# A change to a kernel

A Trainium2 kernel in raw Bass. Each change is traced through the code before it is run; then its result is given, and at the end why.

## The inputs

From the reference program:

~~~python
kernel_name = 'mk_gps_d2_gnn_r32_4f9cf1'
~~~

The reference program's inputs, by name, type and shape:

~~~text
x: float32 [3125, 256]
src: int32 [50000]
dst: int32 [50000]
edge_type_2: int32 [50000]
L0_gnn_W: float32 [3, 2, 256, 256]
L0_gnn_bias: float32 [3, 256]
L0_gnn_loop_w: float32 [3, 256, 256]
L0_gnn_ln_gamma: float32 [3, 256]
L0_gnn_ln_beta: float32 [3, 256]
L0_mix_kln_weight: float32 [8, 1, 32]
L0_mix_kln_bias: float32 [8, 1, 32]
L0_mix_vln_weight: float32 [8, 1, 32]
L0_mix_vln_bias: float32 [8, 1, 32]
L0_ffn_W_fx: float32 [256, 512]
L0_ffn_b_fx: float32 [512]
L0_ffn_W_x: float32 [256, 512]
L0_ffn_b_x: float32 [512]
L0_ffn_W_slice: float32 [64, 64]
L0_ffn_b_slice: float32 [64]
L0_ffn_W_q: float32 [64, 64]
L0_ffn_W_k: float32 [64, 64]
L0_ffn_W_v: float32 [64, 64]
L0_ffn_W_out: float32 [512, 256]
L0_ffn_b_out: float32 [256]
L0_ffn_temperature: float32 [1, 8, 1, 1]
L1_gnn_weight: float32 [256, 256]
L1_gnn_attn_l: float32 [4, 64]
L1_gnn_attn_r: float32 [4, 64]
L1_mix_w_norm1: float32 [256]
L1_mix_w_qkv: float32 [256, 768]
L1_mix_w_out: float32 [256, 256]
L1_mix_b_out: float32 [256]
L1_mix_w_norm2: float32 [256]
L1_ffn_gamma: float32 [256]
L1_ffn_beta: float32 [256]
L1_ffn_Wr: float32 [256, 8]
L1_ffn_br: float32 [8]
L1_ffn_W1: float32 [8, 256, 512]
L1_ffn_b1: float32 [8, 512]
L1_ffn_W2: float32 [8, 512, 256]
L1_ffn_b2: float32 [8, 256]
~~~

## The kernel

This version passes the check below. Parts that the changes do not touch are left out, as marked.

~~~python
from contextlib import ExitStack
import concourse.bass as bass
from concourse import mybir
ALU = mybir.AluOpType
ACT = mybir.ActivationFunctionType
AX = mybir.AxisListType
F32 = mybir.dt.float32
F16 = mybir.dt.float16
I32 = mybir.dt.int32
U32 = mybir.dt.uint32
N = 3125
D = 256
E = 50000
WIN = 25
P = N // WIN
RELS = 2
LAYERS = 3
EC = E // P
SLOT = 128
TILES = (E + WIN * (SLOT - 1)) // SLOT
RING = 16
HALF = RING // 2
TILES += -TILES % RING
HEADS = 8
HC = D // HEADS
SD = 64
INNER = HEADS * SD
GH, GD = 4, 64
EXPERTS, HID = 8, 512
# ... lines 30 to 33 left out
class Order:
    def __init__(self, engine, semaphore, tile=0, per=0):
        self.engine, self.semaphore, self.start, self.per, self.k = engine, semaphore, tile * per, per, 0
    def then(self, instruction):
        instruction.then_inc(self.semaphore, 1)
        self.k += 1
        self.engine.wait_ge(self.semaphore, self.start + self.k)
    def close(self):
        assert self.k == self.per, (self.k, self.per)
def wait_from(engine, semaphore, value):
# ... lines 44 to 63 stand in the diff
    def __init__(self, nc, A, out, keep):
        self.nc, self.A, self.out, self.keep = nc, A, out, keep
        self.X = self.sb(keep, "X", [P, WIN, D])
        self.ident = self.sb(keep, "ident", [128, 128])
        self.tri = self.sb(keep, "tri", [128, 128])
        self.ones = self.sb(keep, "ones", [128, 128])
        self.iota = self.sb(keep, "iota", [128, TILES], F16)
# ... lines 71 to 73 left out
        self.rstd = self.sb(keep, "rstd", [P, WIN])
        self.nmr = self.sb(keep, "nmr", [P, WIN])
        self.stats = self.sb(keep, "stats", [P, WIN, 6])
        self.fin = self.sb(keep, "fin", [P, 4, WIN])
        self.banks = [keep.enter_context(nc.psum_tensor(f"bank{i}", [128, 512], F32)) for i in range(8)]
        self.sems = []
    def sb(self, scope, name, shape, dt=F32):
        return scope.enter_context(self.nc.sbuf_tensor(name, shape, dt))
    def sem(self, *names):
        got = [self.nc.alloc_semaphore(name=n) for n in names]
        self.sems += got
        return got[0] if len(got) == 1 else got
# ... lines 86 to 89 left out
    def normalised(self, out, t):
        return self.nc.vector.tensor_scalar(out, self.X[:, t, :], col(self.rstd, t), col(self.nmr, t), ALU.mult, ALU.add)
    def finish_stats(self, order, var_ready, std_ready, base=0):
        v, fin = self.nc.vector, self.fin
        m0, s0, m1, s1 = (self.stats[:, :, i] for i in (1, 2, 4, 5))
        mean2, d, s, var = (fin[:, i, :] for i in range(4))
# ... lines 96 to 100 left out
        order.then(v.scalar_tensor_tensor(out=var, in0=s, scalar=1.0 / D, in1=d, op0=ALU.mult, op1=ALU.add))
# ... lines 102 to 109 left out
def row_bcast(vector, rows):
    return vector.unsqueeze(0).to_broadcast([rows, vector.shape[0]])
def load_stage(c):
    nc, A = c.nc, c.A
    x_landed, landed, order_s, var_ready, std_ready = c.sem("x_landed", "consts_landed", "load_order", "load_var", "load_std")
    with nc.Block() as block:
        @block.gpsimd
        def _(pool):
            pool.dma_start(c.X[:, :, :], A["x"].rearrange("(p t) d -> p t d", t=WIN)).then_inc(x_landed, 16)
        @block.sync
        def _(sp):
            pairs = [(c.ident, "c_ident"), (c.tri, "c_tri"), (c.iota, "c_iota"), (c.iota_f, "c_iota_f"),
                     (c.blocks, "c_blocks"), (c.heads, "c_heads")]
            for buffer, name in pairs:
                sp.dma_start(buffer[:, :], A[name]).then_inc(landed, 16)
            sp.wait_ge(landed, 16 * len(pairs))
# ... lines 126 to 136 left out
        def _(act):
            c.root(act, var_ready, std_ready)
def mix0_stage(c, mixer):
    nc, A = c.nc, c.A
    with ExitStack() as scope:
        def sb(*a):
            return c.sb(scope, *a)
# ... lines 144 to 150 left out
        landed, order_s, xc_ready, sq_ready, ss_ready, std_ready, z_ready, z_used, zeroed, g_ready = c.sem(
            *("mx_" + n for n in ("landed", "order", "xc_ready", "sq_ready", "ss_ready", "std_ready", "z_ready", "z_used", "zeroed", "g_ready")))
# ... lines 153 to 156 left out
            def _(sp):
                with nc.allow_non_contiguous_dma(reason="512 floats, once"):
                    for i, n in enumerate(("L0_mix_kln_weight", "L0_mix_kln_bias")):
                        sp.dma_start(kcol[:, :, i], A[n].rearrange("(a h) o e -> (h o e) a", a=2)).then_inc(landed, 16)
                for i, n in enumerate(("L0_mix_vln_weight", "L0_mix_vln_bias")):
                    sp.dma_start(vrow[:, i, :], row_bcast(A[n].rearrange("h o e -> (h o e)"), 128)).then_inc(landed, 16)
# ... lines 163 to 183 left out
                def step(t, b):
                    wait_from(dve, z_used, t - 1)
                    for k in range(2):
                        last = v.tensor_tensor(z[:, b, k, 0:128].rearrange("p (h e) -> p h e", e=HC),
                                               xc[:, t, k * 128:(k + 1) * 128].rearrange("p (h e) -> p h e", e=HC),
                                               rz[:, bass.ds(t * HEADS + 4 * k, 4)].unsqueeze(2).to_broadcast([P, 4, HC]), ALU.mult)
                        last.then_inc(z_ready, 1)
# ... lines 191 to 206 left out
            def _(act):
                act.wait_ge(xc_ready, 1)
                nc.scalar.activation(sq[:, :, :], xc[:, :, :], ACT.Square).then_inc(sq_ready, 1)
                act.wait_ge(ss_ready, 1)
                nc.scalar.activation(rz[:, :], rz[:, :], ACT.Sqrt).then_inc(std_ready, 1)
# ... lines 212 to 214 left out
                def step(t, b):
                    pe.wait_ge(z_ready, 2 * t + 2)
                    for k in range(2):
                        zk = z[:, b, k, :]
                        nc.tensor.matmul(c.banks[0][:, 129 * k:129 * k + 129], zk[:, 0:128], zk, start=False, stop=False, skip_group_check=True)
                        last = nc.tensor.matmul(c.banks[1][:, 128 * k:128 * k + 128], c.ones[0:P, :], zk[:, 0:128], start=False, stop=False, skip_group_check=True)
                    last.then_inc(z_used, 1)
# ... lines 222 to 224 left out
def sort_stage(c, slot_row, slot_dst, slot_win):
    nc, A = c.nc, c.A
    with ExitStack() as scope:
        def sb(name, shape, dt=F32):
            return c.sb(scope, "so_" + name, shape, dt)
        masks = sb("masks", [P, WIN, EC], F16)
        raw = sb("raw", [P, 3, EC], I32)
        win, row, rank, code_hi, code_lo, tmp, tile_of, row_of, zero = (
            sb(n, [P, EC])[:, :] for n in ("win", "row", "rank", "code_hi", "code_lo", "tmp", "tile_of", "row_of", "zero"))
        scans = sb("scans", [P, 2, EC])
        counts, ntile, base = sb("counts", [P, WIN]), sb("ntile", [P, WIN]), sb("base", [P, WIN])
        cum, own = sb("cum", [P, WIN + 1]), sb("own", [1, TILES])
        landed, order_s, counted, summed = c.sem("so_landed", "so_order", "so_counted", "so_summed")
        with nc.Block() as block:
            @block.sync
            def _(sp):
                for i, n in enumerate(("dst", "src", "edge_type_2")):
                    sp.dma_start(raw[:, i, :], A[n].rearrange("(p j) -> p j", j=EC)).then_inc(landed, 16)
            @block.vector
            def _(dve):
# ... lines 245 to 282 left out
                for w in range(WIN - 1):
                    order.then(v.scalar_tensor_tensor(out=own[:, :], in0=c.iota[0:1, :], scalar=cum[0:1, w + 1:w + 2], in1=own[:, :], op0=ALU.is_ge, op1=ALU.add))
                order.then(v.tensor_copy(slot_win[:, :], own[:, :]))
            @block.tensor
            def _(pe):
                pe.wait_ge(counted, WIN)
# ... lines 289 to 314 stand in the diff
                order.then(v.tensor_copy(lo, c.banks[1][:, 0:TILES]))
                order.then(v.tensor_scalar(mid, lo, 1.0 / 128, -63.5 / 128, ALU.mult, ALU.add))
                order.then(v.tensor_scalar(mid, mid, ROUND, ROUND, ALU.add, ALU.subtract))
                order.then(v.scalar_tensor_tensor(out=lo, in0=mid, scalar=-128.0, in1=lo, op0=ALU.mult, op1=ALU.add))
# ... lines 319 to 335 stand in the diff
    n_ = lambda name: f"me{layer}_{name}"
    with ExitStack() as scope:
# ... lines 338 to 350 stand in the diff
            def _(sp):
                for r in range(RELS):
# ... lines 353 to 359 stand in the diff
                    sp.wait_ge(y_ready, t + 1)
                    sp.dma_start(ty[:, :, t, :], y[:, b, :].rearrange("p (r d) -> p r d", r=RELS)).then_inc(y_stored[b], 16)
                over_tiles(sp, step)
                sp.wait_ge(y_stored[0], 16 * (WIN // 2 + 1))
                sp.wait_ge(y_stored[1], 16 * (WIN // 2))
            @block.vector
# ... lines 366 to 399 stand in the diff
                    c.root(act, var_ready, std_ready)
                def copy_t(t, b):
                    if not first:
                        act.wait_ge(n_ready, t + 1)
                        nc.scalar.activation(h[:, b, :], h[:, b, :], ACT.Relu).then_inc(h_ready, 1)
                    act.wait_ge(turned, t + 1)
                    wait_from(act, products, t - 1)
                    nc.scalar.activation(hT[:, b, :, :], c.banks[b][:, 0:256].rearrange("p (k n) -> p k n", k=2)[:, :, 0:P], ACT.Copy).then_inc(t_ready, 1)
                def copy_y(t, b):
                    act.wait_ge(products, t + 1)
# ... lines 410 to 416 stand in the diff
                    pe.wait_ge(h_ready, t + 1)
                    wait_from(pe, t_ready, t - 1)
                    for k in range(2):
                        last = nc.tensor.transpose(c.banks[b][:, k * 128:k * 128 + P], h[:, b, k * 128:(k + 1) * 128], c.ident[0:P, 0:P])
                    last.then_inc(turned, 1)
                def multiply(t, b):
                    pe.wait_ge(t_ready, t + 1)
                    wait_from(pe, y_ready, t - 1)
                    wait_from(pe, kept, t - 1)
                    for k in range(2):
# ... lines 427 to 442 stand in the diff
    with ExitStack() as scope:
        def sb(name, shape, dt=F32):
            return c.sb(scope, n_(name), shape, dt)
        index = sb("index", [128, 2, HALF], I32)
        got, hot = sb("got", [128, RING, D]), sb("hot", [128, 4, P])
        index_ready, released, summed, hot_ready, added, zeroed = c.sem(
            *(n_(n) for n in ("index_ready", "released", "summed", "hot_ready", "added", "zeroed")))
        gathered = [c.sem(n_(f"gathered{g}")) for g in range(RING)]
        with nc.Block() as block:
# ... lines 452 to 460 stand in the diff
                                                     bass.IndirectOffsetOnAxis(ap=index[:, k, g:g + 1], axis=0)).then_inc(gathered[k * HALF + g], 16)
                half(0, 0)
                half(HALF, 1)
# ... lines 464 to 469 stand in the diff
                    pe.wait_ge(hot_ready, s + g + 1)
                    wait_from(pe, added, s + g - 3)
                    pe.wait_ge(gathered[g], s + 16)
                    nc.tensor.matmul(c.banks[g % 4][0:P, 0:D], hot[:, g % 4, :], got[:, g, :], start=True, stop=True).then_inc(summed, 1)
                for g in range(RING):
# ... lines 475 to 484 left out
                def add(s, g):
                    w = dve.value_load(slot_win[0:1, bass.ds(s + g, 1)], min_val=0, max_val=WIN - 1)
                    dve.wait_ge(summed, s + g + 1)
                    wait_from(dve, added, s + g)
                    v.tensor_tensor(aggr[:, bass.ds(w, 1), :].rearrange("p o d -> p (o d)"), aggr[:, bass.ds(w, 1), :].rearrange("p o d -> p (o d)"),
                                    c.banks[g % 4][0:P, 0:D], ALU.add).then_inc(added, 1)
# ... lines 491 to 504 left out
    nc, A = c.nc, c.A
    with ExitStack() as scope:
        gamma, normed = c.sb(scope, "go_gamma", [P, D]), c.sb(scope, "go_normed", [P, 2, D])
        landed, order_s, var_ready, std_ready, x_order, var2_ready, std2_ready, added = c.sem(
            *("go_" + n for n in ("landed", "order", "var", "std", "x_order", "var2", "std2", "added")))
        with nc.Block() as block:
            @block.sync
            def _(sp):
                sp.dma_start(gamma[:, :], row_bcast(A["L0_gnn_ln_gamma"][LAYERS - 1], P)).then_inc(landed, 16)
# ... lines 514 to 537 left out
            def _(act):
                c.root(act, var_ready, std_ready)
                c.root(act, var2_ready, std2_ready)
STATS_STEPS = 8
def slice_stage(c):
    nc, A, banks = c.nc, c.A, c.banks
    with ExitStack() as scope:
        def sb(name, shape, dt=F32):
            return c.sb(scope, "sl_" + name, shape, dt)
# ... lines 547 to 587 left out
                def _(act):
                    for k in range(2):
                        act.wait_ge(turned, 4 * k + 4)
                        nc.scalar.activation(w_xT[:, :, k * 128:k * 128 + 128], banks[k][:, :].rearrange("p (a n) -> p a n", a=4), ACT.Copy).then_inc(copied, 1)
# ... lines 592 to 607 left out
        with ExitStack() as s1:
            def qb(name, shape, dt=F32):
                return c.sb(s1, "sla_" + name, shape, dt)
            h, hT = qb("h", [P, 2, D]), qb("hT", [128, 2, 2, P])
            e, w = qb("e", [P, 2, INNER]), qb("w", [P, 2, INNER])
            peak, total = qb("peak", [P, 2, HEADS]), qb("total", [P, 2, HEADS])
            order_s, h_ready, turned, t_ready, logits, e_ready, exped, r_ready, w_ready, w_kept, pooled = c.sem(
                *("sla_" + n for n in ("order", "h_ready", "turned", "t_ready", "logits", "e_ready", "exped", "r_ready", "w_ready", "w_kept", "pooled")))
            by_head = "p (h g) -> p h g"
            with nc.Block() as block:
                @block.vector
                def _(dve):
# ... lines 620 to 622 left out
                    def make_h(t, b):
                        wait_from(dve, pooled, t - 1)
                        c.normalised(h[:, b, :], t).then_inc(h_ready, 1)
                    def softmax(t, b):
# ... lines 627 to 629 left out
                        order.then(v.tensor_reduce(peak[:, b, :], p, AX.X, ALU.max))
                        wait_from(dve, w_ready, t - 1)
                        v.tensor_tensor(eb, p, peak[:, b, :].unsqueeze(2).to_broadcast([P, HEADS, SD]), ALU.subtract).then_inc(e_ready, 1)
# ... lines 633 to 639 stand in the diff
                        pool.wait_ge(r_ready, t + 1)
                        wait_from(pool, pooled, t - 1)
                        wait_from(pool, w_kept, t - 1)
                        nc.gpsimd.tensor_tensor(w[:, b, :].rearrange(by_head, h=HEADS), e[:, b, :].rearrange(by_head, h=HEADS),
                                                total[:, b, :].unsqueeze(2).to_broadcast([P, HEADS, SD]), ALU.mult).then_inc(w_ready, 1)
                    over_tiles(pool, weights)
                @block.scalar
                def _(act):
                    def copy_t(t, b):
                        act.wait_ge(turned, t + 1)
                        wait_from(act, logits, t - 1)
                        nc.scalar.activation(hT[:, b, :, :], banks[b][:, 0:256].rearrange("p (k n) -> p k n", k=2)[:, :, 0:P], ACT.Copy).then_inc(t_ready, 1)
                    def exp(t, b):
                        act.wait_ge(e_ready, t + 1)
# ... lines 654 to 660 stand in the diff
                        pe.wait_ge(h_ready, t + 1)
                        wait_from(pe, t_ready, t - 1)
# ... lines 663 to 670 left out
                    def pool_x(t, b):
                        pe.wait_ge(w_ready, t + 1)
                        for a in range(4):
                            wa = w[:, b, a * 128:(a + 1) * 128]
# ... lines 675 to 681 stand in the diff
            w_fx, b_fx = rb("w_fx", [128, 2, INNER]), rb("b_fx", [1, INNER])
# ... lines 683 to 692 left out
                def _(sp):
                    sp.dma_start(w_fx[:, :, :], A["L0_ffn_W_fx"].rearrange("(k p) n -> p k n", k=2)).then_inc(landed, 16)
                    sp.dma_start(b_fx[:, :], A["L0_ffn_b_fx"].unsqueeze(0)).then_inc(landed, 16)
                    for i, n in enumerate("qkv"):
                        sp.dma_start(w_qkv[:, i, :], A[f"L0_ffn_W_{n}"]).then_inc(landed, 16)
                    sp.dma_start(w_out[:, :, :], A["L0_ffn_W_out"].rearrange("(h c) n -> c h n", c=SD)).then_inc(landed, 16)
# ... lines 699 to 780 left out
        with ExitStack() as s3:
            w, wT = c.sb(s3, "slc_w", [P, 2, INNER]), c.sb(s3, "slc_wT", [128, 2, 4, P])
            order_s, w_ready, turned, t_ready, products, added, var_ready, std_ready = c.sem(
                *("slc_" + n for n in ("order", "w_ready", "turned", "t_ready", "products", "added", "var", "std")))
            with nc.Block() as block:
                @block.gpsimd
                def _(pool):
                    def stage(t, b):
                        wait_from(pool, turned, t - 1)
                        nc.gpsimd.tensor_copy(w[:, b, :], W[:, t, :]).then_inc(w_ready, 1)
                    over_tiles(pool, stage)
                @block.tensor
                def _(pe):
                    def turn(t, b):
# ... lines 795 to 799 left out
                    def multiply(t, b):
                        pe.wait_ge(t_ready, t + 1)
                        wait_from(pe, added, t - 1)
                        o = banks[2 + b][0:P, 0:D]
# ... lines 804 to 810 stand in the diff
                        act.wait_ge(turned, t + 1)
                        wait_from(act, products, t - 1)
                        nc.scalar.activation(wT[:, b, :, :], banks[b][:, :].rearrange("p (a n) -> p a n", a=4)[:, :, 0:P], ACT.Copy).then_inc(t_ready, 1)
                    over_tiles(act, copy_t)
# ... lines 815 to 817 left out
                    def add(t, b):
                        dve.wait_ge(products, t + 1)
                        nc.vector.tensor_tensor(c.X[:, t, :], c.X[:, t, :], banks[2 + b][0:P, 0:D], ALU.add).then_inc(added, 1)
                        dve.wait_ge(added, t + 1)
                        nc.vector.bn_stats(c.stats[:, t, :], c.X[:, t, :]).then_inc(order_s, 1)
# ... lines 823 to 827 left out
def attention_stage(c):
    nc, A, banks = c.nc, c.A, c.banks
    KV = 128 + 4
    with ExitStack() as scope:
        def sb(name, shape, dt=F32):
            return c.sb(scope, "at_" + name, shape, dt)
# ... lines 834 to 837 left out
        XTW = GD * GH + GH
# ... lines 839 to 844 left out
        with ExitStack() as s1:
# ... lines 846 to 859 left out
            with nc.Block() as block:
# ... lines 861 to 872 left out
                    def step(t, b):
                        sp.wait_ge(xt_ready, t + 1)
                        sp.dma_start(tx[:, t, :], xt[:, b, 0:XTW]).then_inc(stored[b], 16)
                        sp.dma_start(tl[:, t, :], xt[:, b, XTW:XTW + GH]).then_inc(stored[b], 16)
# ... lines 877 to 880 left out
                def _(dve):
# ... lines 882 to 897 left out
                    def make_h(t, b):
                        wait_from(dve, turned, t - 1)
                        c.normalised(h[:, b, :], t).then_inc(h_ready, 1)
                    def elu(t, b):
                        dve.wait_ge(products, t + 1)
                        wait_from(dve, kq_ready, 2 * t - 2)
                        r = col(rms, t)
# ... lines 905 to 911 stand in the diff
                        pool.wait_ge(exped, t + 1)
                        nc.gpsimd.tensor_tensor(Q[:, t, :], e[:, b, 0:D], m[:, b, 0:D], ALU.add).then_inc(kq_ready, 1)
                        wait_from(pool, summed, t - 1)
# ... lines 915 to 917 left out
                def _(act):
                    act.wait_ge(ms_ready, 1)
                    nc.scalar.activation(rms[:, :], rms[:, :], ACT.Sqrt).then_inc(rms_std, 1)
                    def copy_t(t, b):
# ... lines 922 to 924 left out
                    def spread(t, b):
                        act.wait_ge(products, t + 1)
                        wait_from(act, summed, t - 1)
                        nc.scalar.activation(v_[:, b, :, 0:128], banks[b][0:P, D:2 * D].rearrange("p (a n) -> p a n", a=2), ACT.Identity, scale=col(rms, t)).then_inc(v_ready, 1)
                        if not isinstance(t, int) or t >= 2:
                            act.wait_ge(stored[b], t * 16 - 16 * b)
# ... lines 931 to 937 stand in the diff
                    def head(t, b):
                        pe.wait_ge(h_ready, t + 1)
# ... lines 940 to 953 left out
                    def sums(t, b):
                        pe.wait_ge(kq_ready, 2 * t + 2)
                        pe.wait_ge(v_ready, t + 1)
                        for a in range(2):
# ... lines 958 to 964 stand in the diff
                return c.sb(s2, "atb_" + name, shape, dt)
            q, qT, z = rb("q", [P, 2, D]), rb("qT", [128, 2, 2, P]), rb("z", [P, 2, 2, 4])
            att, aT = rb("att", [P, 2, D]), rb("aT", [128, 2, 2, P])
            (kv_ready, q_ready, turned, t_ready, products, att_ready, turned2, t2_ready, products2, order_s, h_order, added, got_x, got_l) = c.sem(
                *("atb_" + n for n in ("kv_ready", "q_ready", "turned", "t_ready", "products", "att_ready", "turned2", "t2_ready", "products2",
                                       "order", "h_order", "added", "got_x", "got_l")))
            with nc.Block() as block:
                @block.gpsimd
                def _(pool):
                    def stage(t, b):
                        wait_from(pool, turned, t - 1)
                        nc.gpsimd.tensor_copy(q[:, b, :], Q[:, t, :]).then_inc(q_ready, 1)
# ... lines 977 to 983 left out
                def _(pe):
                    mm = nc.tensor.matmul
                    def turn(t, b):
# ... lines 987 to 996 left out
                    def out(t, b):
# ... lines 998 to 1005 left out
                        for k in range(2):
# ... lines 1007 to 1013 stand in the diff
                        act.wait_ge(turned, t + 1)
                        wait_from(act, products, t - 1)
                        nc.scalar.activation(qT[:, b, :, :], banks[b][:, 0:256].rearrange("p (k n) -> p k n", k=2)[:, :, 0:P], ACT.Copy).then_inc(t_ready, 1)
                    def copy_a(t, b):
# ... lines 1018 to 1024 stand in the diff
                    for a in range(2):
# ... lines 1026 to 1029 left out
                    def divide(t, b):
# ... lines 1031 to 1040 left out
                    def add(t, b):
                        order = Order(dve, h_order, t, 1)
                        order.then(c.normalised(H[:, t, :], t))
                        dve.wait_ge(products2, t + 1)
# ... lines 1045 to 1051 stand in the diff
            score, peak, msg, part = ub("score", [P, WIN, GH]), ub("peak", [P, WIN]), ub("msg", [P, WIN, GD]), ub("part", [P, WIN, GD])
            rs, w_n2, g = ub("rs", [P, WIN]), ub("w_n2", [P, D]), ub("g", [P, 2, D])
            scaled = ub("scaled", [P, 2, D])
            landed, order_s, s_ready, exped, ms_ready, rooted, scaled_ready, g_ready, g_used, x_order, added, var_ready, std_ready, rs_ready = c.sem(
# ... lines 1056 to 1058 left out
                def _(sp):
                    sp.dma_start(w_n2[:, :], row_bcast(A["L1_mix_w_norm2"], P)).then_inc(landed, 16)
# ... lines 1061 to 1099 left out
                def _(pool):
                    def scale(t, b):
                        pool.wait_ge(scaled_ready, t + 1)
                        wait_from(pool, added, t - 1)
                        nc.gpsimd.tensor_tensor(g[:, b, :], scaled[:, b, :], w_n2[:, :], ALU.mult).then_inc(g_ready, 1)
                    pool.wait_ge(landed, 16)
                    over_tiles(pool, scale)
# ... lines 1107 to 1112 left out
                    def scale(t, b):
                        wait_from(act, g_ready, t - 1)
                        nc.scalar.activation(scaled[:, b, :], H[:, t, :], ACT.Copy, scale=col(rs, t)).then_inc(scaled_ready, 1)
# ... lines 1116 to 1118 left out
def router(c, scope, XN, WF):
    nc, A, banks = c.nc, c.A, c.banks
    with ExitStack() as s1:
        def sb(name, shape, dt=F32):
            return c.sb(s1, "ro_" + name, shape, dt)
# ... lines 1124 to 1126 left out
        logit, top, index = sb("logit", [P, 2, EXPERTS]), sb("top", [P, 2, 8]), sb("index", [P, 2, 8], U32)
        tops, picks = sb("tops", [P, WIN, 2]), sb("picks", [P, WIN, 2])
        w1, w2, part = sb("w1", [P, WIN]), sb("w2", [P, WIN]), sb("part", [P, WIN, EXPERTS])
        (landed, order_s, h_ready, turned, t_ready, kept, logits, late_s, gap_ready, exped, passed) = c.sem(
            *("ro_" + n for n in ("landed", "order", "h_ready", "turned", "t_ready", "kept", "logits", "late", "gap", "exped", "passed")))
        with nc.Block() as block:
            @block.sync
            def _(sp):
                with nc.allow_non_contiguous_dma(reason="512 floats, once"):
                    for i, n in enumerate(("L1_ffn_gamma", "L1_ffn_beta")):
                        sp.dma_start(affine[:, i, :], A[n].rearrange("(k p) -> p k", p=128)).then_inc(landed, 16)
                sp.dma_start(w_r[:, :, :], A["L1_ffn_Wr"].rearrange("(k p) n -> p k n", k=2)).then_inc(landed, 16)
                sp.dma_start(b_r[:, :], A["L1_ffn_br"].unsqueeze(0)).then_inc(landed, 16)
            @block.vector
            def _(dve):
                v = nc.vector
                def make_h(t, b):
                    wait_from(dve, turned, t - 1)
                    c.normalised(h[:, b, :], t).then_inc(h_ready, 1)
                def best(t, b):
# ... lines 1147 to 1151 left out
                    dve.sem_inc(passed, 1)
# ... lines 1153 to 1159 stand in the diff
                order.then(v.tensor_scalar(w1[:, :], w2[:, :], 1.0, None, ALU.add))
# ... lines 1161 to 1169 left out
            def _(pool):
                def keep(t, b):
                    pool.wait_ge(t_ready, 2 * t + 2)
                    nc.gpsimd.tensor_copy(XN[:, :, bass.ds(t * P, P)], xT[:, b, :, :]).then_inc(kept, 1)
                over_tiles(pool, keep)
            @block.scalar
            def _(act):
                def copy_t(t, b):
# ... lines 1178 to 1180 left out
                    for k in range(2):
                        nc.scalar.activation(xT[:, b, k, :], banks[b][:, k * 128:k * 128 + P], ACT.Identity,
                                             bias=affine[:, 1, k:k + 1], scale=affine[:, 0, k:k + 1]).then_inc(t_ready, 1)
# ... lines 1184 to 1188 left out
            def _(pe):
                def turn(t, b):
# ... lines 1191 to 1195 left out
                def route(t, b):
                    pe.wait_ge(t_ready, 2 * t + 2)
                    wait_from(pe, order_s, 5 * t - 9)
                    o = banks[2 + b][0:P, 0:EXPERTS]
                    for k in range(2):
# ... lines 1201 to 1207 stand in the diff
    with ExitStack() as scope:
        def sb(name, shape, dt=F32):
            return c.sb(scope, "ex_" + name, shape, dt)
# ... lines 1211 to 1216 left out
        landed, up, hid_ready, down, added, stored = c.sem(*("ex_" + n for n in ("landed", "up", "hid_ready", "down", "added", "stored")))
# ... lines 1218 to 1298 left out
            slot_row = c.sb(graph, "slot_row", [128, TILES], I32)
# ... lines 1300 to 1302 left out
            aggr, selfp = c.sb(graph, "aggr", [P, WIN, D]), c.sb(graph, "selfp", [P, WIN, D])
# ... lines 1304 to 1314 left out
    head = np.arange(128) // HC
# ... lines 1316 to 1336 left out
~~~

## The check

Each version is built for the chip and then run in the instruction-level simulator with its race detector on. The run must end, and the outputs must be finite and agree with the reference within bounds. A version can fail by a data race, a semaphore race, a deadlock, NaN or inf, wrong values, a read of memory that it has not written, or a refusal by the build. The simulator fills memory that was never written with NaN and refuses most reads of bytes that still belong to an earlier tile.

## Change 1, to the kernel above

~~~diff
--- before.py
+++ after.py
@@ -44,20 +44,21 @@
     if isinstance(value, int) and value <= 0:
         return
     engine.wait_ge(semaphore, value)
-def over_tiles(engine, step, ahead=None, count=WIN):
-    def both(t, b):
-        if ahead and not (isinstance(t, int) and t == count - 1):
-            ahead(t + 1, 1 - b)
-        step(t, b)
-    if ahead:
-        ahead(0, 0)
-    both(0, 0)
-    both(1, 1)
-    with engine.Fori(2, count - 1 - count % 2, 2) as i:
-        both(i, 0)
-        both(i + 1, 1)
-    if count % 2:
-        both(count - 1, 0)
+def over_tiles(engine, *steps, count=WIN):
+    steps = [s if isinstance(s, tuple) else (s, 0) for s in steps]
+    most = max(lead for _, lead in steps)
+    def round_(t, b, python):
+        for step, lead in steps:
+            if not python or 0 <= t + lead < count:
+                step(t + lead, (b + lead) % 2)
+    for t in range(-most, 2):
+        round_(t, t % 2, True)
+    pairs = (count - most - 2) // 2
+    with engine.Fori(2, 2 + 2 * pairs - 1, 2) as i:
+        round_(i, 0, False)
+        round_(i + 1, 1, False)
+    for t in range(2 + 2 * pairs, count):
+        round_(t, t % 2, True)
 def col(ap, t):
     return ap[:, bass.ds(t, 1)]
 class Chip:
@@ -289,26 +290,33 @@
                 nc.tensor.matmul(c.banks[0][0:P, 0:WIN], c.ones[0:P, 0:P], counts[:, :], start=True, stop=True)
                 nc.tensor.matmul(c.banks[1][0:P, 0:WIN], c.tri[0:P, 0:P], counts[:, :], start=True, stop=True).then_inc(summed, 1)
         G = 4
-        hot_hi, hot_lo = sb("hot_hi", [P, G, SLOT], F16), sb("hot_lo", [P, G, SLOT], F16)
-        hot_tile = sb("hot_tile", [P, G, TILES], F16)
+        rows16, hi16, lo16 = (sb(n, [P, EC], F16) for n in ("rows16", "hi16", "lo16"))
+        hot_row, hot_hi, hot_lo = (sb(n, [P, 2, G, SLOT], F16) for n in ("hot_row", "hot_hi", "hot_lo"))
+        hot_tile = sb("hot_tile", [P, 2, G, TILES], F16)
         hi, lo, mid = (sb(n, [128, TILES])[:, :] for n in ("hi", "lo", "mid"))
-        hots_ready, hots_used, zeroed, moved, move_order = c.sem("hots_ready", "hots_used", "mv_zeroed", "mv_moved", "mv_order")
+        cast_s, rows_ready, tiles_ready, hi_ready, lo_ready, hots_used, zeroed, moved, move_order = c.sem(
+            *("mv_" + n for n in ("cast", "rows_ready", "tiles_ready", "hi_ready", "lo_ready", "hots_used", "zeroed", "moved", "order")))
+        QUADS = EC // G
+        wide = [P, G, SLOT]
         with nc.Block() as block:
             @block.vector
             def _(dve):
                 v = nc.vector
                 v.memset(c.banks[0][:, :], 0.0).then_inc(zeroed, 1)
                 v.memset(c.banks[1][:, :], 0.0).then_inc(zeroed, 1)
-                def hots(j, g):
-                    wait_from(dve, hots_used, j - (G - 1))
-                    v.tensor_scalar(hot_tile[:, g, :], c.iota[0:P, :], col(tile_of, j), None, ALU.is_equal)
-                    v.tensor_scalar(hot_hi[:, g, :], c.iota[0:P, 0:SLOT], col(row_of, j), col(code_hi, j), ALU.is_equal, ALU.mult)
-                    v.tensor_scalar(hot_lo[:, g, :], c.iota[0:P, 0:SLOT], col(row_of, j), col(code_lo, j), ALU.is_equal, ALU.mult).then_inc(hots_ready, 1)
-                for g in range(G):
-                    hots(g, g)
-                with dve.Fori(G, EC - G + 1, G) as j:
+                for to, of in ((rows16, row_of), (hi16, code_hi), (lo16, code_lo)):
+                    v.tensor_copy(to[:, :], of).then_inc(cast_s, 1)
+                dve.wait_ge(cast_s, 3)
+                def hots(q, b):
+                    wait_from(dve, hi_ready, G * q - G)
+                    wait_from(dve, lo_ready, q - 1)
+                    v.tensor_tensor(hot_row[:, b, :, :], c.iota[0:P, 0:SLOT].unsqueeze(1).to_broadcast(wide),
+                                    rows16[:, bass.ds(q * G, G)].unsqueeze(2).to_broadcast(wide), ALU.is_equal).then_inc(rows_ready, 1)
+                    wait_from(dve, hots_used, q - 1)
                     for g in range(G):
-                        hots(j + g, g)
+                        last = v.tensor_scalar(hot_tile[:, b, g, :], c.iota[0:P, :], col(tile_of, q * G + g), None, ALU.is_equal)
+                    last.then_inc(tiles_ready, 1)
+                over_tiles(dve, hots, count=QUADS)
                 dve.wait_ge(moved, 1)
                 order = Order(dve, move_order)
                 order.then(v.tensor_copy(hi, c.banks[0][:, 0:TILES]))
@@ -319,17 +327,35 @@
                 order.then(v.tensor_scalar(slot_dst[:, :], lo, -1.0, None, ALU.add))
                 order.then(v.scalar_tensor_tensor(out=hi, in0=hi, scalar=8.0, in1=mid, op0=ALU.mult, op1=ALU.add))
                 order.then(v.tensor_copy(slot_row[:, :], hi))
+            @block.scalar
+            def _(act):
+                def codes(q, b):
+                    act.wait_ge(rows_ready, q + 1)
+                    wait_from(act, hots_used, q - 1)
+                    for g in range(G):
+                        nc.scalar.activation(hot_hi[:, b, g, :], hot_row[:, b, g, :], ACT.Copy, scale=col(code_hi, q * G + g)).then_inc(hi_ready, 1)
+                over_tiles(act, codes, count=QUADS)
+            @block.gpsimd
+            def _(pool):
+                def codes(q, b):
+                    pool.wait_ge(rows_ready, q + 1)
+                    wait_from(pool, hots_used, q - 1)
+                    nc.gpsimd.tensor_tensor(hot_lo[:, b, :, :], hot_row[:, b, :, :], lo16[:, bass.ds(q * G, G)].unsqueeze(2).to_broadcast(wide), ALU.mult).then_inc(lo_ready, 1)
+                pool.wait_ge(cast_s, 3)
+                over_tiles(pool, codes, count=QUADS)
             @block.tensor
             def _(pe):
                 pe.wait_ge(zeroed, 2)
-                def add(j, g):
-                    pe.wait_ge(hots_ready, j + 1)
-                    nc.tensor.matmul(c.banks[0][:, 0:TILES], hot_hi[:, g, :], hot_tile[:, g, :], start=False, stop=False, skip_group_check=True)
-                    nc.tensor.matmul(c.banks[1][:, 0:TILES], hot_lo[:, g, :], hot_tile[:, g, :], start=False, stop=False, skip_group_check=True).then_inc(hots_used, 1)
-                with pe.Fori(0, EC - G + 1, G) as j:
+                def add(q, b):
+                    pe.wait_ge(tiles_ready, q + 1)
+                    pe.wait_ge(lo_ready, q + 1)
                     for g in range(G):
-                        add(j + g, g)
-                pe.wait_ge(hots_used, EC)
+                        pe.wait_ge(hi_ready, G * q + g + 1)
+                        nc.tensor.matmul(c.banks[0][:, 0:TILES], hot_hi[:, b, g, :], hot_tile[:, b, g, :], start=False, stop=False, skip_group_check=True)
+                        last = nc.tensor.matmul(c.banks[1][:, 0:TILES], hot_lo[:, b, g, :], hot_tile[:, b, g, :], start=False, stop=False, skip_group_check=True)
+                    last.then_inc(hots_used, 1)
+                over_tiles(pe, add, count=QUADS)
+                pe.wait_ge(hots_used, QUADS)
                 pe.sem_inc(moved, 1)
 def message_stage(c, layer, aggr, selfp, mixer, table_y):
     nc, A, first = c.nc, c.A, layer == 0
@@ -338,13 +364,14 @@
         def sb(name, shape, dt=F32):
             return c.sb(scope, n_(name), shape, dt)
         w_rel, w_self = sb("w_rel", [128, 2, RELS * D]), sb("w_self", [128, 2, D])
-        bias = sb("bias", [1, 2, D])
+        bias = sb("bias", [P, 2, D])
         gamma = sb("gamma", [P, D])
-        h, normed = sb("h", [P, 2, D]), sb("normed", [P, 2, D])
+        h, normed, own = sb("h", [P, 2, D]), sb("normed", [P, 2, D]), sb("own", [P, 2, D])
+        loads = RELS + 3 + (not first)
         hT, y = sb("hT", [128, 2, 2, P]), sb("y", [P, 2, RELS * D])
         ty = table_y.rearrange("(r p t) d -> p r t d", r=RELS, t=WIN)
-        landed, order_s, var_ready, std_ready, n_ready, h_ready, turned, t_ready, products, y_ready, kept = c.sem(
-            *(n_(n) for n in ("landed", "order", "var", "std", "n_ready", "h_ready", "turned", "t_ready", "products", "y_ready", "kept")))
+        landed, order_s, var_ready, std_ready, n_ready, h_ready, turned, t_ready, products, y_ready, kept, normed_s, scaled_s, bias_s = c.sem(
+            *(n_(n) for n in ("landed", "order", "var", "std", "n_ready", "h_ready", "turned", "t_ready", "products", "y_ready", "kept", "normed", "scaled", "bias")))
         y_stored = [c.sem(n_(f"y_stored{i}")) for i in range(2)]
         with nc.Block() as block:
             @block.sync
@@ -353,7 +380,7 @@
                     sp.dma_start(w_rel[:, :, r * D:(r + 1) * D], A["L0_gnn_W"][layer, r].rearrange("(k p) n -> p k n", k=2)).then_inc(landed, 16)
                 sp.dma_start(w_self[:, :, :], A["L0_gnn_loop_w"][layer].rearrange("(k p) n -> p k n", k=2)).then_inc(landed, 16)
                 for i, n in enumerate(("L0_gnn_bias", "L0_gnn_ln_beta")):
-                    sp.dma_start(bias[:, i, :], A[n][layer].unsqueeze(0)).then_inc(landed, 16)
+                    sp.dma_start(bias[:, i, :], row_bcast(A[n][layer], P)).then_inc(landed, 16)
                 if not first:
                     sp.dma_start(gamma[:, :], row_bcast(A["L0_gnn_ln_gamma"][layer - 1], P)).then_inc(landed, 16)
                 def step(t, b):
@@ -366,34 +393,42 @@
             def _(dve):
                 v = nc.vector
                 if not first:
-                    dve.wait_ge(landed, 96)
                     with dve.Fori(0, WIN) as t:
                         v.bn_stats(c.stats[:, t, :], aggr[:, t, :]).then_inc(order_s, 1)
                     dve.wait_ge(order_s, WIN)
                     order = Order(dve, order_s)
                     order.k = WIN
                     c.finish_stats(order, var_ready, std_ready)
-                    start = order.k
-                def make_h(t, b):
+                def first_h(t, b):
                     wait_from(dve, turned, t - 1)
-                    if first:
-                        c.normalised(h[:, b, :], t).then_inc(h_ready, 1)
-                        return
-                    order = Order(dve, order_s, t, 2)
-                    order.start = order.start + start
-                    order.then(v.tensor_scalar(normed[:, b, :], aggr[:, t, :], col(c.rstd, t), col(c.nmr, t), ALU.mult, ALU.add))
-                    order.then(v.tensor_tensor(normed[:, b, :], normed[:, b, :], gamma[:, :], ALU.mult))
+                    c.normalised(h[:, b, :], t).then_inc(h_ready, 1)
+                def norm(t, b):
+                    v.tensor_scalar(normed[:, b, :], aggr[:, t, :], col(c.rstd, t), col(c.nmr, t), ALU.mult, ALU.add).then_inc(normed_s, 1)
+                def scale(t, b):
+                    dve.wait_ge(normed_s, t + 1)
+                    v.tensor_tensor(normed[:, b, :], normed[:, b, :], gamma[:, :], ALU.mult).then_inc(scaled_s, 1)
+                def add_self(t, b):
+                    dve.wait_ge(scaled_s, t + 1)
+                    wait_from(dve, turned, t - 1)
                     v.tensor_tensor(h[:, b, :], normed[:, b, :], selfp[:, t, :], ALU.add).then_inc(n_ready, 1)
+                def add_h(t, b):
+                    c.normalised(own[:, b, :], t).then_inc(normed_s, 1)
+                    dve.wait_ge(normed_s, t + 1)
+                    v.tensor_tensor(c.X[:, t, :], c.X[:, t, :], own[:, b, :], ALU.add).then_inc(scaled_s, 1)
                 def keep(t, b):
                     dve.wait_ge(products, t + 1)
+                    last = v.tensor_tensor(selfp[:, t, :], bias[:, 0, :], c.banks[4 + b][0:P, 0:D], ALU.add)
                     if first:
-                        v.tensor_scalar(selfp[:, t, :], c.banks[4 + b][0:P, 0:D], 1.0, None, ALU.mult)
-                        v.tensor_tensor(c.X[:, t, :], c.X[:, t, :], h[:, b, :], ALU.add).then_inc(order_s, 1)
-                        dve.wait_ge(order_s, t + 1)
-                        v.tensor_tensor(c.X[:, t, :], c.X[:, t, :], c.banks[4 + b][0:P, D:2 * D], ALU.add).then_inc(kept, 1)
-                    else:
-                        v.tensor_scalar(selfp[:, t, :], c.banks[4 + b][0:P, 0:D], 1.0, None, ALU.mult).then_inc(kept, 1)
-                over_tiles(dve, keep, make_h)
+                        dve.wait_ge(scaled_s, t + 1)
+                        last = v.tensor_tensor(c.X[:, t, :], c.X[:, t, :], c.banks[4 + b][0:P, D:2 * D], ALU.add)
+                    last.then_inc(kept, 1)
+                dve.wait_ge(landed, 16 * loads)
+                v.tensor_tensor(bias[:, 0, :], bias[:, 0, :], bias[:, 1, :], ALU.add).then_inc(bias_s, 1)
+                dve.wait_ge(bias_s, 1)
+                if first:
+                    over_tiles(dve, (first_h, 2), (add_h, 1), keep)
+                else:
+                    over_tiles(dve, (add_self, 2), (scale, 3), (norm, 4), keep)
             @block.scalar
             def _(act):
                 if not first:
@@ -410,7 +445,7 @@
                     if not isinstance(t, int) or t >= 2:
                         act.wait_ge(y_stored[b], t * 8 - 8 * b)
                     nc.scalar.activation(y[:, b, :], c.banks[2 + b][0:P, :], ACT.Copy).then_inc(y_ready, 1)
-                over_tiles(act, copy_y, copy_t)
+                over_tiles(act, (copy_t, 1), copy_y)
             @block.tensor
             def _(pe):
                 def turn(t, b):
@@ -427,16 +462,14 @@
                         nc.tensor.matmul(c.banks[2 + b][0:P, :], hT[:, b, k, :], w_rel[:, k, :], start=(k == 0), stop=(k == 1))
                     own = c.banks[4 + b][0:P, 0:D]
                     for k in range(2):
-                        nc.tensor.matmul(own, hT[:, b, k, :], w_self[:, k, :], start=(k == 0), stop=False, skip_group_check=True)
-                    for i in range(2):
-                        last = nc.tensor.matmul(own, c.ones[0:1, 0:P], bias[0:1, i, :], start=False, stop=(i == 1), skip_group_check=True)
+                        last = nc.tensor.matmul(own, hT[:, b, k, :], w_self[:, k, :], start=(k == 0), stop=(k == 1), skip_group_check=True)
                     if first:
                         for k in range(2):
                             last = nc.tensor.matmul(c.banks[4 + b][0:P, D + 128 * k:D + 128 * k + 128], hT[:, b, k, :], mixer[:, k, :],
                                                     start=False, stop=True, skip_group_check=True)
                     last.then_inc(products, 1)
-                pe.wait_ge(landed, 80 if first else 96)
-                over_tiles(pe, multiply, turn)
+                pe.wait_ge(landed, 16 * loads)
+                over_tiles(pe, (turn, 1), multiply)
 def gather_stage(c, layer, aggr, table_y, slot_row, slot_dst, slot_win):
     nc = c.nc
     n_ = lambda name: f"ga{layer}_{name}"
@@ -452,9 +485,7 @@
             @block.gpsimd
             def _(pool):
                 def half(s, k):
-                    wait_from(pool, summed, s - HALF)
-                    nc.gpsimd.tensor_copy(index[:, k, :], slot_row[:, bass.ds(s, HALF)]).then_inc(index_ready, 1)
-                    pool.wait_ge(index_ready, s // HALF + 1)
+                    pool.wait_ge(index_ready, s + HALF)
                     pool.sem_inc(released, 1)
                     for g in range(HALF):
                         nc.gpsimd.indirect_dma_start(got[:, k * HALF + g, :], None, table_y,
@@ -464,6 +495,16 @@
                 with pool.Fori(RING, TILES - RING + 1, RING) as s:
                     half(s, 0)
                     half(s + HALF, 1)
+            @block.scalar
+            def _(act):
+                def stage(s, k):
+                    wait_from(act, summed, s - HALF)
+                    nc.scalar.activation(index[:, k, :], slot_row[:, bass.ds(s, HALF)], ACT.Copy).then_inc(index_ready, HALF)
+                stage(0, 0)
+                stage(HALF, 1)
+                with act.Fori(RING, TILES - RING + 1, RING) as s:
+                    stage(s, 0)
+                    stage(s + HALF, 1)
             @block.tensor
             def _(pe):
                 def total(s, g):
@@ -633,7 +674,7 @@
                         dve.wait_ge(exped, t + 1)
                         order.then(v.tensor_reduce(total[:, b, :], eb, AX.X, ALU.add))
                         v.reciprocal(total[:, b, :], total[:, b, :]).then_inc(r_ready, 1)
-                    over_tiles(dve, softmax, make_h)
+                    over_tiles(dve, (make_h, 1), softmax)
                 @block.gpsimd
                 def _(pool):
                     def weights(t, b):
@@ -654,7 +695,7 @@
                         nc.scalar.activation(e[:, b, :], e[:, b, :], ACT.Exp).then_inc(exped, 1)
                         act.wait_ge(w_ready, t + 1)
                         nc.scalar.activation(W[:, t, :], w[:, b, :], ACT.Copy).then_inc(w_kept, 1)
-                    over_tiles(act, exp, copy_t)
+                    over_tiles(act, (copy_t, 1), exp)
                 @block.tensor
                 def _(pe):
                     def head(t, b):
@@ -675,7 +716,7 @@
                             nc.tensor.matmul(banks[4 + a // 2][:, (a % 2) * D:(a % 2 + 1) * D], wa, h[:, b, :], start=False, stop=False, skip_group_check=True)
                             last = nc.tensor.matmul(banks[6][:, a:a + 1], wa, c.ones[0:P, 0:1], start=False, stop=False, skip_group_check=True)
                         last.then_inc(pooled, 1)
-                    over_tiles(pe, pool_x, head)
+                    over_tiles(pe, (head, 1), pool_x)
         with ExitStack() as s2:
             def rb(name, shape, dt=F32):
                 return c.sb(s2, "slb_" + name, shape, dt)
@@ -804,7 +845,7 @@
                         for a in range(4):
                             nc.tensor.matmul(o, wT[:, b, a, :], M[:, a, :], start=(a == 0), stop=False)
                         nc.tensor.matmul(o, c.ones[0:1, 0:P], b_out[:, :], start=False, stop=True).then_inc(products, 1)
-                    over_tiles(pe, multiply, turn)
+                    over_tiles(pe, (turn, 1), multiply)
                 @block.scalar
                 def _(act):
                     def copy_t(t, b):
@@ -905,7 +946,7 @@
                         qk = banks[4 + b][0:P, :]
                         v.tensor_scalar(e[:, b, :], qk, r, 0.0, ALU.mult, ALU.min)
                         v.tensor_scalar(m[:, b, :], qk, r, 0.0, ALU.mult, ALU.max).then_inc(e_ready, 1)
-                    over_tiles(dve, elu, make_h)
+                    over_tiles(dve, (make_h, 1), elu)
                 @block.gpsimd
                 def _(pool):
                     def join(t, b):
@@ -931,7 +972,7 @@
                         nc.scalar.activation(xt[:, b, :], banks[2 + b][0:P, 0:XTW + GH], ACT.Copy).then_inc(xt_ready, 1)
                         act.wait_ge(e_ready, t + 1)
                         nc.scalar.activation(e[:, b, :], e[:, b, :], ACT.Exp).then_inc(exped, 1)
-                    over_tiles(act, spread, copy_t)
+                    over_tiles(act, (copy_t, 1), spread)
                 @block.tensor
                 def _(pe):
                     mm = nc.tensor.matmul
@@ -958,7 +999,7 @@
                             last = mm(banks[6][:, 129 * a:129 * a + 129], k_[:, b, a * 128:a * 128 + 128], v_[:, b, a, :], start=False, stop=False, skip_group_check=True)
                         last.then_inc(summed, 1)
                     pe.wait_ge(sums_order, 1)
-                    over_tiles(pe, sums, head)
+                    over_tiles(pe, (head, 1), sums)
         H = sb("H", [P, WIN, D])
         with ExitStack() as s2:
             def rb(name, shape, dt=F32):
@@ -1007,7 +1048,7 @@
                             mm(o, aT[:, b, k, :], w_out[:, k, :], start=(k == 0), stop=False)
                         mm(o, c.ones[0:1, 0:P], b_out[:, :], start=False, stop=True).then_inc(products2, 1)
                     pe.wait_ge(kv_ready, 1)
-                    over_tiles(pe, out, turn)
+                    over_tiles(pe, (turn, 1), out)
                 @block.scalar
                 def _(act):
                     def copy_q(t, b):
@@ -1018,7 +1059,7 @@
                         act.wait_ge(turned2, t + 1)
                         wait_from(act, products2, t - 1)
                         nc.scalar.activation(aT[:, b, :, :], banks[4 + b][:, 0:256].rearrange("p (k n) -> p k n", k=2)[:, :, 0:P], ACT.Copy).then_inc(t2_ready, 1)
-                    over_tiles(act, copy_a, copy_q)
+                    over_tiles(act, (copy_q, 1), copy_a)
                 @block.vector
                 def _(dve):
                     v, order = nc.vector, Order(dve, order_s)
@@ -1045,7 +1086,7 @@
                         v.tensor_tensor(H[:, t, :], H[:, t, :], banks[6 + b][0:P, 0:D], ALU.add).then_inc(added, 1)
                         dve.wait_ge(added, t + 1)
                         v.bn_stats(c.stats[:, t, :], H[:, t, :])
-                    over_tiles(dve, add, divide)
+                    over_tiles(dve, (divide, 1), add)
         with ExitStack() as s3:
             def ub(name, shape, dt=F32):
                 return c.sb(s3, "atc_" + name, shape, dt)
@@ -1153,7 +1194,7 @@
                     order.then(v.max_index(index[:, b, :], top[:, b, :], logit[:, b, :]))
                     order.then(v.tensor_scalar(tops[:, t, :], top[:, b, 0:2], 1.0, None, ALU.mult))
                     order.then(v.tensor_scalar(picks[:, t, :], index[:, b, 0:2], 1.0, None, ALU.mult))
-                over_tiles(dve, best, make_h)
+                over_tiles(dve, (make_h, 1), best)
                 order = Order(dve, late_s)
                 v.tensor_tensor(w1[:, :], tops[:, :, 1], tops[:, :, 0], ALU.subtract).then_inc(gap_ready, 1)
                 dve.wait_ge(exped, 1)
@@ -1201,7 +1242,7 @@
                         nc.tensor.matmul(o, xT[:, b, k, :], w_r[:, k, :], start=(k == 0), stop=False)
                     nc.tensor.matmul(o, c.ones[0:1, 0:P], b_r[:, :], start=False, stop=True).then_inc(logits, 1)
                 pe.wait_ge(landed, 64)
-                over_tiles(pe, route, turn)
+                over_tiles(pe, (turn, 1), route)
 def expert_stage(c):
     nc, A, banks = c.nc, c.A, c.banks
     KH = HID // 128
~~~

### Trace

1. Hunks in order.
 - `over_tiles`: steps become `(step, lead)` pairs.
 - Sort, second half: buffers `rows16, hi16, lo16, hot_row`, doubled `hot_hi, hot_lo, hot_tile`, semaphores `cast, rows_ready, tiles_ready, hi_ready, lo_ready`; work spread over DVE, ACT, Pool, PE; banks 0 and 1.
 - `message_stage`: `bias` becomes `[P, 2, D]`, `own` is new, semaphores `normed_s, scaled_s, bias_s`; the DVE steps are split; the bias matmuls on banks 4 and 5 go.
 - `gather_stage`: the index copy moves from Pool to ACT, with `index_ready` raised by `HALF`.
 - `sla`, `slc`, `ata`, `atb` and router: calls rewritten as `(ahead, 1), step`.

2. `over_tiles`, lead 1, count 25: python rounds t=-1,0,1; `pairs = 22//2 = 11`; `Fori(2, 23, 2)` gives i=2..22, so rounds 2..23, with lead index at most 24; the tail is round 24. Lead 2: pairs 10, rounds 2..21, tail 22..24. Lead 4: pairs 9, rounds 2..19, lead index at most 23, tail 20..24. Lead 0, count 100: pairs 49, rounds 2..99, no tail. Parity `(b + lead) % 2` matches t+lead, and `-4 % 2` is 0. Every index runs once. With lead 1 the order is ahead(t+1), then step(t), as in the old code. The rewritten calls therefore issue the same sequence.

3. Sort numbers: EC = 50000/125 = 400, QUADS = 100, TILES = 416. Is `hot_row[b]` overwritten too early? `wait_from(dve, hi_ready, G * q - G)` at q=2 asks for 4, which is ACT's quad 0; `lo_ready, q - 1` asks for 1, which is Pool's quad 0. At q=99 they ask for 392 and 98, meaning quads 0..97. Both readers of the buffer are covered.

4. `hot_hi`, `hot_lo` and `hot_tile` each wait `hots_used` at q-1 before slot q%2 is rewritten; the increment sits on the last matmul of the quad. PE waits `tiles_ready` q+1, `lo_ready` q+1 and `hi_ready` 4q+g+1 before each pair. At q=99, g=3 that is 400, exactly the ACT total. Final `hots_used` is 100 = QUADS.

5. Could the four engines lock? At q=0 and q=1 the back waits are skipped or zero; DVE then needs ACT and Pool of q-2 and PE of q-2. None of those needs a later DVE quad. No cycle.

6. New operands: `lo16` is written by DVE and Pool waits `cast_s` 3; `rows16` is read by DVE after the same wait. ACT reads fp32 `code_hi`, finished in an earlier block, as a `[P,1]` scale; `scale=col(rs, t)` with Copy is already a form in the kernel. `hi16` is written and never read. Does fp16 lose bits? `iota` is already F16, rows are below 128, and the old product was stored in F16 too, so the codes had to fit there already. Pool touches SBUF only.

7. Space: hot buffers and casts add 2400 + 6144 - 2048 + 3328 = 9824 bytes per partition. Sort scratch is about 65 KB, beside X (25.6 KB): far from 208 KiB on the printed sizes.

8. Message, first layer. DVE round t: `first_h(t+2)`, `add_h(t+1)`, `keep(t)`. Round -2 makes h(0); round -1 makes h(1), adds X(0); round 0: h(2) waits `turned` 1, met by turn(0), then `keep(0)` waits `products` 1, which needs turn(1) with `h_ready` 2, already given. Round 1: h(3) waits `turned` 2, from turn(1); products 2 needs turn(2) with `h_ready` 3, given in round 0. Round 24 runs only `keep(24)`. This does not lock.

9. Does `add_h(t)` change X before `first_h(t)` has read it? `first_h(t)` comes a round earlier on the same strict-FIFO engine, and `own` is computed after it; `dve.wait_ge(normed_s, t + 1)` stands before the X write. `keep` waits `scaled_s` t+1 before the second add to X. `own[b]` was last read by `add_h(t-2)`, followed by the waited `normed_s` of t-1. These are closed.

10. Later layers: `add_self(t+2)`, `scale(t+3)`, `norm(t+4)`, `keep(t)`. Is `normed` with two slots enough for lead 4 against lead 2? norm(t+4) overwrites the slot add_self(t+2) reads, issued just before it on DVE with scale(t+3) between. Write after write is covered, since add_self waited `scaled_s` t+3. The remaining hazard is write after read without a semaphore: both are in DVE's strict FIFO, and the Trainium skill's VectorE page says the next op does not start until the pipe empties, with an exception for ops that are not held. Its measured stale cases are reads after writes. An earlier streaming read with a whole instruction between leaves no plausible overlap, but this is the thinnest ordering here.

11. `h[b]` in those layers: add_self waits `turned` t-1, so turn(t-2) has read it; ACT's Relu waits `n_ready` t+1 and PE waits `h_ready`. `selfp[t+2]` is read before `keep(t+2)` replaces it, because that needs products depending on that h.

12. Landed counts: first 16*(2+3) = 80; otherwise 96; DMAs are 2 + 1 + 2 (+1). DVE waits this before touching `bias` and `gamma`; `bias_s` orders the in-place sum before `keep`. The early `landed` wait removed from DVE guarded only loads that the statistics of `aggr` do not read.

13. PSUM: `own` now starts at k=0 and stops at k=1; mixer columns 256..511 have bits cleared by that start, and each is written once, so they overwrite. `keep` takes one PSUM input and one SBUF input, which is legal.

14. Gather: ACT `stage(s, k)` waits `summed` s-8, so matmuls 0..s-9 are done and index slot s-16..s-9 is consumed. Pool waits `index_ready` s+8: after stage(0) it is 8, after stage(8) 16, and the last, s=408, asks 416 = 52*8. The removed Pool `summed` wait, which also guarded `got`, is carried by ACT's wait. Indices below 6250 are exact through fp32.

15. Is `then_inc(index_ready, HALF)` legal on an activation? The Trainium skill's overview lists compute semaphores as incrementing by 1; no printed builder check enforces that, and every other compute increment here is 1. This is a real risk of refusal, but not demonstrated. Whether an unseen ACT block already stands in gather, and the total of semaphores (13 more), cannot be settled from printed lines.

16. Weighing: counts, slots and waits agree throughout. The riskiest new access is `norm(t+4)` over the slot of `add_self(t+2)`, closed by DVE's in-order queue; the chief build risk is the increment of 8. The forecast is a pass, with a build refusal as the main alternative.

Verdict before the run: it passes the check (chance of passing: 71 in 100).

### Result

The version failed with a data race.

~~~text
RaceCondition: Single-core race (core 0)
WRITE(me1_normed) without proper synchronization with prior op READ(me1_normed) which is DVE instruction #1796, but this WRITE is only synchronized with DVE instructions through #1795.
Prior Instruction I-2511 : DVE TensorTensor wait:S[me1_scaled]>=1 out=[dt.float32@me1_h_set:[[512, 125], [1, 256]]] in=[dt.float32@me1_normed_set:[[512, 125], [1, 256]], dt.float32@selfp_set:[[6400, 125], [1, 256]]] op=AluOpType.add  update:S[me1_n_ready]++1
Current Instruction I-2514 : DVE TensorScalarPtr out=[dt.float32@me1_normed_set:[[512, 125], [1, 256]]] in=[dt.float32@aggr_set+512:[[6400, 125], [1, 256]], dt.float32@rstd_set+2:[[25, 125], [1, 1]], dt.float32@nmr_set+2:[[25, 125], [1, 1]]] op0=AluOpType.mult reverse0=False op1=AluOpType.add reverse1=False apply_transpose=False is_tensor_scalar_addr=False is_scalar_tensor_tensor=False is_tensor_tensor_scan=False negate_second_output=False  update:S[me1_normed]++1
~~~

## Trying a fix

Both instructions are on DVE in `me1`. The prior I-2511, DVE #1796, is `add_self(0)` reading `normed` slot 0. The current I-2514 is `norm(2)`, shown by offset 2 in `rstd`, overwriting that slot. Python round -2 issues `add_self(0)`, `scale(1)`, `norm(2)`. Nothing waits for the read: `add_self(0)` waits `scaled_s` 1, which covers only earlier DVE work, hence #1795. Queue order is not accepted as completion, which is where step 10 goes wrong. The change set this off by splitting the ordered `make_h` into leads 2, 3 and 4. A repair must make `norm(t)` wait for `add_self(t-2)`, whose increment raises `n_ready` to t-1. Two slots then suffice. The similar reuse of `own` is already covered by the `scaled_s` wait in `keep`.

~~~diff
--- before.py
+++ after.py
@@ -404,4 +404,5 @@
                     c.normalised(h[:, b, :], t).then_inc(h_ready, 1)
                 def norm(t, b):
+                    wait_from(dve, n_ready, t - 1)
                     v.tensor_scalar(normed[:, b, :], aggr[:, t, :], col(c.rstd, t), col(c.nmr, t), ALU.mult, ALU.add).then_inc(normed_s, 1)
                 def scale(t, b):
~~~

`norm(2)` waits `n_ready` 1, raised by `add_self(0)`. In the loop `norm(i+4)` waits i+3, exactly the count after `add_self(i+2)`, issued earlier in the same round. Thus no cycle arises, and `norm(0)` and `norm(1)` skip the wait. No buffer or semaphore is added. The `own` slots and the slot written by `scale` are ordered by existing waits. The remaining risk is a second fault in a later stage that this race hid, which seems modest. Chance of passing: 88 in 100.

The patched version passed the check.

The pass confirms that the added `n_ready` wait cures the fault; the patched version was not run on a chip. It gives up only the freedom of `norm(t+4)` to start before `add_self(t+2)` completes. Two readings in the try are wrong. "hence #1795": the `scaled_s` 1 wait reaches only `scale(0)`; #1795 is `norm(1)`, reached by the `normed_s` 2 wait in `scale(1)`. "Nothing waits for the read" is too wide: ACT waits on `n_ready`, but no wait on DVE ahead of `norm(2)` covered that read.

## Why change 1 failed

The race detector's rule, taken from its message, is that of two VectorE compute instructions the later needs a wait or an explicit drain covering the earlier one's read of bytes it overwrites. The old `make_h` was protected because `make_h(t+1)` waited for its own norm, issued after the add of t.

The chip is unclear. The Trainium skill's VectorE page lets an op that is not held start earlier, but its measured stale cases are reads after writes, and one intervening op removes those.

The trace in hindsight. Step 10 reached the exact pair, saw that no semaphore covered it, then closed it with "no plausible overlap". It took queue order plus one intervening instruction as enough for the race detector, and it noted the exception for ops that are not held without applying it.

Step 9 already used the right test: `own` is safe because the `normed_s` wait is met by an instruction issued after the earlier read. The same test in round -2 fails, since `dve.wait_ge(normed_s, t + 1)` in `scale(1)` is met by `norm(1)`, issued before `add_self(0)`. Step 16 repeated step 10's closure as "closed by DVE's in-order queue".

Step 15's worry did not materialise: the build accepted `then_inc(index_ready, HALF)`, which stands unchanged in the patched version.

To carry over. When a software pipeline puts several steps of one VectorE queue at different leads over a two-slot buffer, find, ahead of each overwrite, an explicit drain issued after the last read of that slot, or a wait met by that read or by work ordered after it, such as a later compute instruction of the same queue. VectorE queue order alone does not satisfy this race detector.
